# A change to a kernel

A Trainium2 kernel in raw Bass. Each change is traced through the code before it is run; then its result is given, and at the end why.

## The inputs

From the reference program:

~~~python
kernel_name = 'mk_flamingo_gated_d1_seqx_r4_69a3da'
~~~

The reference program's inputs, by name, type and shape:

~~~text
x: float32 [8, 256, 1024]
ctx_4096: float32 [8, 256, 1024]
g_xattn: float32 [1]
g_ffn: float32 [1]
L0_xattn_Wt: float32 [256, 256]
L0_xattn_Wp: float32 [256, 256]
L0_xattn_Wg: float32 [256, 256]
L0_xattn_Wz: float32 [256, 32]
L0_xattn_gn_w: float32 [256]
L0_xattn_gn_b: float32 [256]
L0_ffn_A_w: float32 [512, 1024]
L0_ffn_B_w: float32 [1024, 512]
L0_ffn_Wq_w: float32 [16, 1024]
L0_ffn_keys: float32 [64, 16]
~~~

## The kernel

This version passes the check below. Parts that the changes do not touch are left out, as marked.

~~~python
import concourse.bass as bass
from concourse import mybir
from contextlib import ExitStack
import math
def flamingo_block(nc, x, ctx, xT, cT, wt, wzT, wpT, wg, aT, bT, wq, keysT, norms, out):
    f32 = mybir.dt.float32
    f32r = mybir.dt.float32r
    ALU = mybir.AluOpType
    ACT = mybir.ActivationFunctionType
    NB, T, P, D = x.shape
    C = T * P
    HALF = 512
    NH = D // HALF
    GROUP = 32
    GPT = P // GROUP
    NN = aT.shape[2]
    RD, NE = keysT.shape
    RANK = NN // NE
    KD = D // P
    KN = NN // P
    KH = KD // 2
    ZC = NN + NE
    ZH = ZC // 2
    E0 = ZH // RANK
    E1 = NE - E0
    EPS = 1e-5
    FFN_SCALE = 32 / 16
    TAKEN = -3.0e38
    USES = T * NH
    N_LOTS = KD + KN * NH
    with ExitStack() as stack:
        def sb(name, shape, dt=f32):
            return stack.enter_context(nc.sbuf_tensor(name, shape, dt))
# ... lines 34 to 38 left out
        def sem(name):
            return stack.enter_context(nc.semaphore(name))
        def sems(name, n):
            return [sem(f"{name}{i}") for i in range(n)]
        A_hi, A_lo, A_raw = split("A", [P, KD, ZC])
        with nc.sbuf_tensor("xT_first", [P, KD, C], f32) as xT_first, nc.sbuf_tensor("cT_first", [P, KD, C], f32) as cT_first:
# ... lines 45 to 48 left out
        Wg_sb = sb("Wg_sb", [P, T, C])
        x_sb, c_sb = sb("x_sb", [P, T, D]), [sb(f"c_sb{i}", [P, T, D]) for i in range(2)]
        c_hi, c_lo = sb("c_hi", [P, T, D], f32r), sb("c_lo", [P, T, D], f32r)
        xT_hi, xT_lo, xT_raw = split("xT", [P, KD, C])
        cT_hi, cT_lo, cT_raw = split("cT", [P, KD, C])
        uw = [sb(f"uw{i}", [P, T, D]) for i in range(2)]
        hT_hi, hT_lo = sb("hT_hi", [P, T, KD * P], f32r), sb("hT_lo", [P, T, KD * P], f32r)
        zg_sb = sb("zg_sb", [P, NN])
        zT_hi, zT_lo = sb("zT_hi", [P, T, KN * P], f32r), sb("zT_lo", [P, T, KN * P], f32r)
# ... lines 58 to 63 stand in the diff
        gnw_t, gnb_t = sb("gnw_t", [P, T]), sb("gnb_t", [P, T])
        x_st, x_mv = sb("x_st", [P, T, NH * 6]), sb("x_mv", [P, T, 2])
        x_ve, x_rs, neg_x = sb("x_ve", [P, T]), sb("x_rs", [P, T]), sb("neg_x", [P, T])
        c_sum, beta = sb("c_sum", [P, T]), sb("beta", [P, T])
        u_st, u_mv, neg_u = sb("u_st", [P, T, NH * 6]), sb("u_mv", [P, T, 2]), sb("neg_u", [P, T])
        w_sq, w_ve, w_rs = sb("w_sq", [P, T]), sb("w_ve", [P, T]), sb("w_rs", [P, T])
        u_dev = sb("u_dev", [P, T])
        att_var, va = sb("att_var", [P, 2 * T]), sb("va", [P, 2 * T])
        att, a2 = sb("att", [P, T]), sb("a2", [P, T])
        y_ve, y_rs = sb("y_ve", [P, T]), sb("y_rs", [P, T])
        slope, kappa, kappa0 = sb("slope", [P, T]), sb("kappa", [P, T]), sb("kappa0", [P, T])
# ... lines 75 to 78 left out
        flat0 = uw[0][:, :, :].rearrange("p t d -> p (t d)")
        wt_nat = flat0[:, 0:HALF].rearrange("p (t c) -> p t c", t=T)
# ... lines 81 to 86 stand in the diff
                return A_hi[:, j, 0:NN], A_lo[:, j, 0:NN], A_raw[:, j, 0:NN]
            h, i = divmod(j - KD, KN)
            cols = slice(h * HALF, (h + 1) * HALF)
            return B_hi[:, i, cols], B_lo[:, i, cols], B_raw[:, i, cols]
        z_ps = [stack.enter_context(nc.psum_tensor(f"z_ps{i}", [P, HALF], f32)) for i in range(2)]
        t_ps = [stack.enter_context(nc.psum_tensor(f"t_ps{i}", [P, HALF], f32)) for i in range(2)]
        w_ps = [stack.enter_context(nc.psum_tensor(f"w_ps{i}", [P, HALF], f32)) for i in range(4)]
# ... lines 94 to 115 left out
        x_var, x_rstd, beta_done, x_shifted, c_scaled, xt_done = (
            sem("x_var"), sem("x_rstd"), sem("beta_done"), sem("x_shifted"), sem("c_scaled"), sem("xt_done"))
        gram_done, cb_done, cb_s, M_fixed, M_hi_s, M_lo_s = (
            sem("gram_done"), sem("cb_done"), sem("cb_s"), sem("M_fixed"), sem("M_hi_s"), sem("M_lo_s"))
        u_done, u_mean, u_copied, u_stats = sem("u_done"), sem("u_mean"), sem("u_copied"), sem("u_stats")
        n_done, mean_sum, mean_read, att_rows, u_rows = (
            sem("n_done"), sem("mean_sum"), sem("mean_read"), sem("att_rows"), sem("u_rows"))
        va_sum, va_read, y_var, y_rstd = sem("va_sum"), sem("va_read"), sem("y_var"), sem("y_rstd")
        w_done, w_squared, w_rstd, kappa_done, res_done = (
            sem("w_done"), sem("w_squared"), sem("w_rstd"), sem("kappa_done"), sem("res_done"))
        hT_done, hT_hi_s, hT_lo_s = sem("hT_done"), sem("hT_hi_s"), sem("hT_lo_s")
        z_done, max_done, exp_done, zg_done = sem("z_done"), sem("max_done"), sem("exp_done"), sem("zg_done")
# ... lines 128 to 133 stand in the diff
        def from_second(n, t):
            return T * (n - 1) + t + 1
        def from_third(n, h):
            return NH * (n - 2) + h + 1
        def per_use(n, k):
            return USES * n + k + 1
        def half_of(h):
            return slice(h * KH, (h + 1) * KH)
        def use(k):
# ... lines 143 to 155 stand in the diff
                for h in range(NH):
                    if n >= 2 and h == 0:
                        sp.wait_ge(gram_done, per_tile(n - 1, T - 1))
                    sp.dma_start(xT_raw[:, half_of(h), :], xT[n][:, half_of(h), :]).then_inc(xT_in[h], 16)
                    sp.dma_start(cT_raw[:, half_of(h), :], cT[n][:, half_of(h), :]).then_inc(cT_in[h], 16)
            def load_first_transposes():
                for h in range(NH):
                    sp.dma_start(xT_first[:, half_of(h), :], xT[0][:, half_of(h), :]).then_inc(first_xT_in[h], 16)
                    sp.dma_start(cT_first[:, half_of(h), :], cT[0][:, half_of(h), :]).then_inc(first_cT_in[h], 16)
            def load_x(n):
                for t in range(T):
                    if n > 0:
                        sp.wait_ge(xt_done, per_tile(n - 1, t))
# ... lines 169 to 175 stand in the diff
                for h in range(NH):
                    cols = slice(h * HALF, (h + 1) * HALF)
                    sp.dma_start(c_sb[0][:, :, cols],
                                 ctx[0].rearrange("t p d -> p t d")[:, :, cols]).then_inc(c_in[h], 16)
            def load_lot(j):
                source = aT[j] if j < KD else bT[(j - KD) % KN][:, (j - KD) // KN * HALF:((j - KD) // KN + 1) * HALF]
                sp.dma_start(lot(j)[2], source).then_inc(lot_in[j], 16)
            def store(n, t):
                sp.wait_ge(out_added, per_use(n, NH * t + NH - 1))
                sp.dma_start(out[n, t], uw[n % 2][:, t, :]).then_inc(stored[t], 16)
# ... lines 186 to 190 left out
            sp.dma_start(Wp_raw[:, :, :], wpT).then_inc(wp_in, 16)
            sp.dma_start(Wg_sb[:, :, :], wg).then_inc(wg_in, 16)
# ... lines 193 to 196 left out
            load_x(1)
            for j in range(KD + KN, N_LOTS):
# ... lines 199 to 212 stand in the diff
                sp.dma_start(out[NB - 1, t][:, cols], uw[(NB - 1) % 2][:, t, cols]).then_inc(stored[t], 16)
            for t in range(T):
                sp.wait_ge(stored[t], 16 * (NB - 1 + NH))
        @block.gpsimd
        def _(pool):
            pool.memset(ident[:, :], 0.0).then_inc(pool_set, 1)
# ... lines 219 to 244 left out
            def cT_low(h, n):
                transposes_low(h, n, cT_hi, cT_lo, cT_raw, cT_hi_s, cT_lo_s)
            def c_low(n):
                for t in range(T):
                    pool.wait_ge(c_hi_s, per_tile(n, t))
                    for cols in pieces():
                        last = pool.tensor_tensor(c_lo[:, t, cols], c_sb[n % 2][:, t, cols],
                                                  c_hi[:, t, cols].bitcast(f32), ALU.subtract)
                    last.then_inc(c_lo_s, 1)
            def x_shift(n):
                pool.wait_ge(beta_done, n + 1)
                for t in range(T):
                    pool.tensor_scalar(x_sb[:, t, :], x_sb[:, t, :], 1.0, beta[:, t:t + 1], ALU.mult,
                                       ALU.add).then_inc(x_shifted, 1)
            def x_add(n):
                for t in range(T):
                    pool.wait_ge(c_scaled, per_tile(n, t))
                    for cols in pieces():
                        last = pool.tensor_tensor(c_sb[n % 2][:, t, cols], c_sb[n % 2][:, t, cols], x_sb[:, t, cols],
                                                  ALU.add)
                    last.then_inc(xt_done, 1)
            def x_root(n):
                pool.wait_ge(x_var, n + 1)
                pool.tensor_tensor(x_rs[:, :], x_ve[:, :], minus_half[:, :], ALU.pow).then_inc(x_rstd, 1)
            def y_root(n):
                pool.wait_ge(y_var, n + 1)
                pool.tensor_tensor(y_rs[:, :], y_ve[:, :], minus_half[:, :], ALU.pow).then_inc(y_rstd, 1)
            def w_root(n):
                pool.wait_ge(w_squared, per_tile(n, T - 1))
                step(pool.tensor_tensor(w_ve[:, :], w_sq[:, :], eps[:, :], ALU.add))
                settle()
                pool.tensor_tensor(w_rs[:, :], w_ve[:, :], minus_half[:, :], ALU.pow).then_inc(w_rstd, 1)
            x_root(0)
            x_add(0)
            lot_low(0)
            lot_low(1)
            y_root(0)
            pool.wait_ge(w_done, per_tile(0, T - 1))
            for j in range(KH + 1, KD):
# ... lines 284 to 290 left out
            x_root(1)
            x_add(1)
            y_root(1)
            pool.wait_ge(w_done, per_tile(1, T - 1))
            xT_low(0, 2)
            cT_low(0, 2)
# ... lines 297 to 315 stand in the diff
            act.dma_start(wq_sb, wq).then_inc(wq_in, 16)
            act.dma_start(keys_sb, keysT).then_inc(keys_in, 16)
            act.dma_start(norms_sb[:, :], norms).then_inc(norms_in, 16)
            def xT_high(h, n):
                act.wait_ge(xT_in[h], 16 * n)
                act.activation(xT_hi[:, half_of(h), :], xT_raw[:, half_of(h), :], ACT.Copy).then_inc(xT_hi_s, 1)
            def cT_high(h, n):
                act.wait_ge(cT_in[h], 16 * n)
                act.activation(cT_hi[:, half_of(h), :], cT_raw[:, half_of(h), :], ACT.Copy).then_inc(cT_hi_s, 1)
            def c_high(t, n):
# ... lines 326 to 328 left out
                elif n > 1:
                    act.wait_ge(u_done, per_use(n - 1, USES - 1))
# ... lines 331 to 335 left out
                act.activation(c_hi[:, t, :], c_sb[n % 2][:, t, :], ACT.Copy,
                               accum_out=c_sum[:, t:t + 1]).then_inc(c_hi_s, 1)
            def cb_copy(n):
# ... lines 339 to 345 stand in the diff
                    act.activation(att_var[:, T + t:T + t + 1], u_dev[:, t:t + 1], ACT.Identity, scale=u_dev[:, t:t + 1],
                                   bias=u_mv[:, t, 1:2]).then_inc(u_rows, 1)
            def M_high(n):
                act.wait_ge(x_rstd, n + 1)
                for t in range(T):
                    act.wait_ge(M_fixed, per_tile(n, t))
                    act.activation((M_first if n == 0 else M_hi)[:, t, :], gram_bank(n, t)[:, 0:C], ACT.Copy,
                                   scale=x_rs[:, t:t + 1]).then_inc(M_hi_s, 1)
            def u_copy(n):
                for k in u_uses(n):
                    t, cols = use(k)
                    if k % NH == 0:
                        act.wait_ge(u_mean, u_tile(n, t))
                        if n > 1:
# ... lines 360 to 367 stand in the diff
                    if n > 0:
                        act.wait_ge(w_squared, per_tile(n, t) - 1)
                    act.activation(squares, uw[n % 2][:, t, :], ACT.Square, scale=1.0 / math.sqrt(D),
                                   accum_out=w_sq[:, t:t + 1]).then_inc(w_squared, 1)
            def hT_high(t, n):
                for g in range(2):
                    act.wait_ge(hT_done, per_use(n, 2 * t + g))
                    act.activation(hT_hi[:, t, g * HALF:(g + 1) * HALF], t_ps[g][:, :],
                                   ACT.Copy).then_inc(hT_hi_s, 1)
            def offsets(n):
                act.wait_ge(w_done, per_tile(n, 0))
                for t in range(T):
                    act.activation(kappa0[:, t:t + 1], beta[:, t:t + 1], ACT.Identity, scale=-1.0,
                                   bias=gnb_t[:, t:t + 1]).then_inc(kappa0_done, 1)
                act.wait_ge(kappa0_done, per_tile(n, T - 1))
                for t in range(T):
                    act.activation(kappa[:, t:t + 1], u_dev[:, t:t + 1], ACT.Identity, scale=slope[:, t:t + 1],
                                   bias=kappa0[:, t:t + 1]).then_inc(kappa_done, 1)
            def residual(n):
                act.wait_ge(kappa_done, per_tile(n, T - 1))
                act.wait_ge(w_squared, per_tile(n, T - 1))
                act.wait_ge(hT_done, per_use(n, USES - 1))
                for t in range(T):
                    act.activation(uw[n % 2][:, t, :], uw[n % 2][:, t, :], ACT.Identity,
                                   bias=kappa[:, t:t + 1]).then_inc(res_done, 1)
# ... lines 393 to 401 left out
            def exps(t, n):
                act.wait_ge(max_done, per_tile(n, t))
                act.activation(gate_space(t, n)[0], sc[:, :], ACT.Exp, bias=neg_max[:, 0:1]).then_inc(exp_done, 1)
            def zT_high(t, n):
                act.wait_ge(zT_done, per_tile(n, t))
                act.activation(zT_hi[:, t, :], t_ps[0][:, :], ACT.Copy).then_inc(zT_hi_s, 1)
# ... lines 408 to 451 left out
            xT_high(0, 2)
            cT_high(0, 2)
            xT_high(1, 2)
            hT_high(0, 1)
            cT_high(1, 2)
# ... lines 457 to 484 stand in the diff
            exps(1, NB - 1)
            zT_high(1, NB - 1)
        @block.vector
        def _(dve):
# ... lines 489 to 498 left out
            def x_plus_ctx(n):
                dve.wait_ge(c_lo_s, from_second(n, T - 1))
                for t in range(T):
                    dve.wait_ge(x_shifted, per_tile(n - 2, t))
                    dve.scalar_tensor_tensor(c_sb[n % 2][:, t, :], c_sb[n % 2][:, t, :], tg[:, 0:1], x_sb[:, t, :],
                                             ALU.mult, ALU.add).then_inc(xt_done, 1)
# ... lines 505 to 515 left out
            def x_stats(n):
                for t in range(T):
                    x_row_stats(t, n)
                x_moments(n)
            def minus_means(n):
                dve.wait_ge(c_hi_s, per_tile(n, T - 1))
                if n > 0:
                    dve.wait_ge(kappa_done, per_tile(n - 1, T - 1))
                dve.scalar_tensor_tensor(beta[:, :], c_sum[:, :], ntg[:, 0:1], x_mv[:, :, 0],
                                         ALU.mult, ALU.subtract).then_inc(beta_done, 1)
            def gram_fix(n):
                dve.wait_ge(cb_s, n + 1)
                settle()
                for t in range(T):
                    dve.wait_ge(gram_done, per_tile(n, t))
                    dve.scalar_tensor_tensor(gram_bank(n, t)[:, 0:C], cb_sb[:, :], neg_x[:, t:t + 1], gram_bank(n, t)[:, 0:C],
                                             ALU.mult, ALU.add).then_inc(M_fixed, 1)
            def M_low(n):
                for t in range(T):
                    dve.wait_ge(M_hi_s, per_tile(n, t))
                    dve.scalar_tensor_tensor(M_lo[:, t, :], gram_bank(n, t)[:, 0:C], x_rs[:, t:t + 1],
                                             M_hi[:, t, :].bitcast(f32), ALU.mult, ALU.subtract).then_inc(M_lo_s, 1)
            def u_statistics(n):
                for t in u_tiles(n):
                    for h in range(NH):
                        k = NH * t + h
                        dve.wait_ge(u_done, u_use(n, k))
                        step(dve.bn_stats(u_st[:, t, 6 * h:6 * h + 6], w_ps[k][:, :]))
                    settle()
                    instruction = dve.bn_aggr(u_mv[:, t, :], u_st[:, t, :])
                    instruction.then_inc(u_stats, 1)
                    dve.wait_ge(u_stats, u_tile(n, t))
                    dve.tensor_scalar(neg_u[:, t:t + 1], u_mv[:, t, 0:1], -1.0, None, ALU.mult).then_inc(u_mean, 1)
            def att_reduce(n):
                dve.wait_ge(n_done, n + 1)
# ... lines 551 to 559 stand in the diff
                dve.tensor_tensor(u_dev[:, :], u_mv[:, :, 0], t_ps[1][:, 0:T], ALU.subtract).then_inc(mean_read, 1)
                if n >= 2:
                    dve.wait_ge(mean_read, n + 1)
                    step(dve.tensor_tensor(a2[:, :], u_dev[:, :], u_dev[:, :], ALU.mult))
                    settle()
                    dve.tensor_tensor(att_var[:, T:2 * T], a2[:, :], u_mv[:, :, 1], ALU.add).then_inc(u_rows, T)
            def slopes(n, meanwhile=None):
                dve.wait_ge(va_sum, n + 1)
                dve.tensor_copy(va[:, :], t_ps[1][:, 0:2 * T]).then_inc(va_read, 1)
# ... lines 569 to 574 left out
                for t in range(T):
                    last = dve.tensor_scalar(y_ve[:, t:t + 1], a2[:, t:t + 1], va[:, T + t:T + t + 1], EPS,
                                             ALU.mult, ALU.add)
                last.then_inc(y_var, 1)
                if meanwhile:
                    meanwhile()
                dve.wait_ge(y_rstd, n + 1)
                step(dve.tensor_tensor(slope[:, :], att[:, :], y_rs[:, :], ALU.mult))
                settle()
            def first_w(k):
                t, cols = use(k)
                dve.wait_ge(u_copied, per_use(0, k))
                dve.wait_ge(xt_done, per_tile(0, t))
                dve.scalar_tensor_tensor(uw[0][:, t, cols], uw[0][:, t, cols], slope[:, t:t + 1],
                                         c_sb[0][:, t, cols], ALU.mult, ALU.add).then_inc(
                                             w_done if k % NH == NH - 1 else w_half, 1)
            def w_tiles(n):
                for t in range(T):
                    dve.wait_ge(u_copied, u_use(n, NH * t + NH - 1))
                    dve.wait_ge(xt_done, per_tile(n, t))
                    dve.scalar_tensor_tensor(uw[n % 2][:, t, :], uw[n % 2][:, t, :], slope[:, t:t + 1],
                                             c_sb[n % 2][:, t, :], ALU.mult, ALU.add).then_inc(w_done, 1)
            def hT_low(t, n, halves=range(2)):
                for g in halves:
                    at = (slice(None), t, slice(g * HALF, (g + 1) * HALF))
# ... lines 600 to 605 stand in the diff
                                  ALU.subtract).then_inc(zT_lo_s, 1)
            def gate(t, n):
# ... lines 608 to 623 left out
                step(dve.scalar_tensor_tensor(eg[:, :], sc2[:, :], TAKEN, ex, ALU.is_equal, ALU.mult,
                                              accum_out=g_sum[:, :]))
                settle()
                step(dve.reciprocal(g_rec, g_sum[:, :]))
# ... lines 628 to 637 stand in the diff
                        banks[i][:, 0:k * RANK].rearrange("p (e r) -> p e r", r=RANK), g_scale[:, :],
                        eg[:, e:e + k].unsqueeze(2).to_broadcast([P, k, RANK]), ALU.mult, ALU.mult)
                last.then_inc(zg_done, 1)
            def add_out(k, n):
                t, cols = use(k)
                dve.wait_ge(res_done, per_tile(n, t))
                dve.wait_ge(out_done, per_use(n, k))
# ... lines 645 to 648 left out
            for g in range(GPT):
                rows = slice(g * GROUP, g * GROUP + GROUP)
# ... lines 651 to 702 left out
            hT_low(0, 1)
            add_out(2, 0)
# ... lines 705 to 731 stand in the diff
            gate(1, NB - 1)
            add_out(0, NB - 1)
            zT_low(1, NB - 1)
            for k in range(1, USES):
                add_out(k, NB - 1)
        @block.tensor
        def _(pe):
            def whole_gram(n, between={}):
                rows, columns = ((xT_first, cT_first), (xT_raw, cT_raw))[n]
# ... lines 741 to 754 left out
            def gram(n):
                for t in range(T):
                    pe.wait_ge(out_added, per_use(n - 2, t))
                    for k in range(KD):
                        if k % KH == 0 and t == 0:
                            pe.wait_ge(xT_lo_s, from_third(n, k // KH))
                            pe.wait_ge(cT_lo_s, from_third(n, k // KH))
                        for a, c in ((xT_hi, cT_hi), (xT_hi, cT_lo), (xT_lo, cT_hi)):
                            last = pe.matmul(gram_bank(n, t)[:, 0:C], a[:, k, t * P:(t + 1) * P], c[:, k, :],
                                             start=(k == 0 and a is xT_hi and c is cT_hi),
                                             stop=(k == KD - 1 and a is xT_lo))
# ... lines 766 to 775 stand in the diff
                pe.wait_ge(wu_s, 1)
                for k in range(USES):
                    t, cols = use(k)
                    if t == 0:
                        pe.wait_ge(c_in[k], 16)
                    for c in range(T):
                        last = pe.matmul(w_ps[k][:, :], Wu_first[:, c, t * P:(t + 1) * P], c_sb[0][:, c, cols],
                                         start=(c == 0), stop=(c == T - 1))
                    last.then_inc(u_done, 1)
# ... lines 785 to 792 stand in the diff
                    if n == 1:
# ... lines 794 to 799 stand in the diff
                        for w, v in ((Wu_hi, c_hi), (Wu_hi, c_lo), (Wu_lo, c_hi)):
                            last = pe.matmul(w_ps[k][:, :], w[:, c, rows], v[:, c, cols],
                                             start=(c == 0 and w is Wu_hi and v is c_hi),
                                             stop=(c == T - 1 and w is Wu_lo))
                    last.then_inc(u_done, 1)
                    if i in between:
                        between[i]()
            def first_n():
                pe.wait_ge(wp_in, 16)
                pe.wait_ge(M_hi_s, per_tile(0, T - 1))
                for t in range(T):
                    for c in range(T):
                        last = pe.matmul(z_ps[0][:, t * C:(t + 1) * C], Wp_raw[:, c, t * P:(t + 1) * P],
                                         M_first[:, c, :], start=(c == 0), stop=(c == T - 1))
                last.then_inc(n_done, 1)
            def n_product(n):
                pe.wait_ge(M_lo_s, from_second(n, T - 1))
# ... lines 817 to 827 stand in the diff
            def group_means(n):
                pe.wait_ge(u_stats, per_tile(n, T - 1))
                pe.wait_ge(cb_s, n + 1)
                pe.matmul(t_ps[1][:, 0:T], group_mean[:, :], u_mv[:, :, 0], start=True,
                          stop=True).then_inc(mean_sum, 1)
            def group_att_var(n):
                pe.wait_ge(att_rows, per_tile(n, T - 1))
                pe.wait_ge(u_rows, per_tile(n, T - 1))
                pe.matmul(t_ps[1][:, 0:2 * T], group_mean[:, :], att_var[:, :], start=True,
                          stop=True).then_inc(va_sum, 1)
            def hT(t, n):
                for g in range(2):
                    if n == 0 and g == 0:
                        pe.wait_ge(w_half, t + 1)
                    else:
                        pe.wait_ge(w_done, per_tile(n, t))
                    if t > 0:
                        pe.wait_ge(hT_lo_s, per_use(n, g))
                    elif g == 0 and n > 0:
# ... lines 847 to 858 stand in the diff
                    if n == 0 and t == 0 and not low:
                        by_dve = range(2, KH + 1)
                        pe.wait_ge(lot_lo_s if k in by_dve else lot_lo_p,
                                   k - 1 if k in by_dve else k + 1 if k < 2 else k - len(by_dve) + 1)
                    for w in (A_hi,) if low else (A_hi, A_lo):
                        for i in range(2):
                            last = pe.matmul(banks[i][:, 0:ZH], (hT_lo if low else hT_hi)[:, t, k * P:k * P + P],
# ... lines 866 to 869 left out
                last.then_inc(z_done, 1)
            def zT(t, n):
                pe.wait_ge(zg_done, per_tile(n, t))
                if t == 0:
                    pe.wait_ge(hT_lo_s, per_use(n, USES - NH))
# ... lines 875 to 881 stand in the diff
                pe.wait_ge(zT_hi_s, per_tile(n, t))
                if n + 1 < NB:
                    pe.wait_ge(u_copied, u_use(n + 1, k))
                for j in range(KN):
                    if n == 0 and t == 0:
                        pe.wait_ge(lot_lo_p, KH + 1 + KN * k + j + 1)
# ... lines 888 to 931 left out
            group_means(1)
            out_product(0, 0)
            n_product(1)
            zT(1, 0)
            out_product(1, 0, {1: lambda: group_att_var(1)})
# ... lines 937 to 957 stand in the diff
            z_product(1, last_n, {(KD - 2, 0): lambda: zT(0, last_n)})
            out_product(0, last_n)
            out_product(1, last_n, {2: lambda: zT(1, last_n)})
            out_product(2, last_n)
            out_product(3, last_n)
def kernel(**inputs):
    import numpy as np
    import concourse.bacc as bacc
# ... lines 966 to 971 stand in the diff
    wz = np.asarray(inputs["L0_xattn_Wz"])
    wzT = np.zeros((128, 2, 128), np.float32)
# ... lines 974 to 981 left out
    laid = {
        "x": x.reshape(8, 2, 128, 1024),
        "ctx": ctx.reshape(8, 2, 128, 1024),
        "xT": columns(x),
        "cT": columns(ctx),
        "wt": rows(np.asarray(inputs["L0_xattn_Wt"])),
# ... lines 988 to 996 stand in the diff
    nc = bacc.Bacc("TRN2", target_bir_lowering=False, num_devices=1)
    arrays, views = {}, []
    for name in laid:
        a = np.ascontiguousarray(laid[name])
# ... lines 1001 to 1006 left out
~~~

## The check

Each version is built for the chip and then run in the instruction-level simulator with its race detector on. The run must end, and the outputs must be finite and agree with the reference within bounds. A version can fail by a data race, a semaphore race, a deadlock, NaN or inf, wrong values, a read of memory that it has not written, or a refusal by the build. The simulator fills memory that was never written with NaN and refuses most reads of bytes that still belong to an earlier tile.

## Change 1, to the kernel above

~~~diff
--- before.py
+++ after.py
@@ -58,6 +58,8 @@
         M_hi, M_lo = sb("M_hi", [P, T, C], f32r), sb("M_lo", [P, T, C], f32r)
         cb_sb, products = sb("cb_sb", [P, C]), sb("products", [P, T, C])
         stage = sb("stage", [P, D + NE])
+        w_scratch = nc.dram_tensor("w_scratch", (T, P, D), f32).ap()
+        z_scratch = nc.dram_tensor("z_scratch", (T, P, NN), f32).ap()
         ident, group_mean = sb("ident", [P, P]), sb("group_mean", [P, P])
         minus_half, eps = sb("minus_half", [P, T]), sb("eps", [P, T])
         norms_sb, tg, tg2, ntg = sb("norms_sb", [P, 2 + 2 * T]), sb("tg", [P, 2]), sb("tg2", [P, 1]), sb("ntg", [P, 1])
@@ -81,6 +83,7 @@
         wz_sb = flat0[:, HALF:HALF + T * P].rearrange("p (t o) -> p t o", t=T)
         wq_sb, keys_sb = stage[0:RD, 0:D], stage[0:RD, D:D + NE]
         Wu_first = products
+        z_turned = products[:, :, :].rearrange("p t c -> p (t c)")
         M_first = zg_sb[:, :].rearrange("p (t c) -> p t c", t=T)
         def lot(j):
             if j < KD:
@@ -128,6 +131,7 @@
         zT_done, zT_hi_s, zT_lo_s = sem("zT_done"), sem("zT_hi_s"), sem("zT_lo_s")
         out_done, out_added = sem("out_done"), sem("out_added")
         kappa0_done, w_half = sem("kappa0_done"), sem("w_half")
+        w_out, w_back, z_out, z_back = sems("w_out", T), sems("w_back", T), sems("z_out", T), sems("z_back", T)
         block = stack.enter_context(nc.Block())
         def per_tile(n, t):
             return T * n + t + 1
@@ -143,13 +147,23 @@
             t, h = divmod(k, NH)
             return t, slice(h * HALF, (h + 1) * HALF)
         def u_tiles(n):
-            return (1, 0) if n == 1 else range(T)
+            return (1, 0) if n > 0 else range(T)
         def u_uses(n):
             return [NH * t + h for t in u_tiles(n) for h in range(NH)]
         def u_tile(n, t):
             return per_tile(n, list(u_tiles(n)).index(t))
         def u_use(n, k):
             return per_use(n, u_uses(n).index(k))
+        def turned_h(n):
+            return n >= 2
+        def turned_z(t, n):
+            return 1 <= n < NB - 1 and not (t == 1 and n == NB - 2)
+        def n_bank(n):
+            return z_ps[0] if n < 2 else t_ps[0]
+        def cb_bank(n):
+            return t_ps[1] if n < 3 else z_ps[1]
+        def parts(a):
+            return a.rearrange("p (c j) -> p j c", c=P)
         @block.sync
         def _(sp):
             def load_transposes(n):
@@ -169,7 +183,9 @@
                     sp.dma_start(x_sb[:, t, :], x[n, t]).then_inc(x_in[t], 16)
             def load_c(n):
                 for t in range(T):
-                    if n > 1:
+                    if n > 1 and turned_h(n - 2):
+                        sp.wait_ge(hT_done, per_use(n - 2, NH * t + 1))
+                    elif n > 1:
                         sp.wait_ge(w_done, per_tile(n - 2, t))
                     sp.dma_start(c_sb[n % 2][:, t, :], ctx[n, t]).then_inc(c_in[n % 2 * T + t], 16)
             def load_first_c():
@@ -199,14 +215,49 @@
                 load_lot(j)
             load_transposes(1)
             load_c(2)
-            for b in range(NB - 1):
-                if b + 2 < NB:
-                    load_transposes(b + 2)
-                    load_x(b + 2)
-                if b + 3 < NB:
-                    load_c(b + 3)
-                for t in range(T):
-                    store(b, t)
+            def back(scratch, i):
+                return scratch.rearrange("(g r) (i d) -> i r g d", g=4, i=4)[i]
+            def turn_z(t, n):
+                sp.wait_ge(zg_done, per_tile(n, t))
+                sp.dma_start(z_scratch[t], zg_sb[:, :]).then_inc(z_out[t], 16)
+                sp.wait_ge(z_out[t], 16 * n)
+                if t > 0:
+                    sp.wait_ge(zT_done, per_tile(n, t - 1))
+                elif n > 1:
+                    sp.wait_ge(zT_done, per_tile(n - 1, T - 1))
+                for i in range(4):
+                    sp.dma_start(z_turned[32 * i:32 * i + 32, :].rearrange("r (g d) -> r g d", g=4),
+                                 back(z_scratch[t], i)).then_inc(z_back[t], 16)
+            def turn_w(n):
+                for t in range(T):
+                    sp.wait_ge(w_done, per_tile(n, t))
+                    sp.dma_start(w_scratch[t], uw[n % 2][:, t, :]).then_inc(w_out[t], 16)
+                for t in range(T):
+                    sp.wait_ge(w_out[t], 16 * (n - 1))
+                    for i in range(4):
+                        sp.dma_start(c_sb[n % 2][32 * i:32 * i + 32, t, :].rearrange("r (g d) -> r g d", g=4),
+                                     back(w_scratch[t], i)).then_inc(w_back[t], 16)
+            load_transposes(2)
+            load_x(2)
+            load_c(3)
+            for t in range(T):
+                store(0, t)
+            for b in range(1, NB - 1):
+                m = b + 1
+                if b > 1 and m + 1 < NB:
+                    load_x(m + 1)
+                turn_z(0, b)
+                if b == 1:
+                    load_transposes(m + 1)
+                    load_x(m + 1)
+                turn_w(m)
+                if turned_z(1, b):
+                    turn_z(1, b)
+                store(b, 0)
+                if m + 2 < NB:
+                    load_c(m + 2)
+                    load_transposes(m + 2)
+                store(b, 1)
             for k in range(USES):
                 t, cols = use(k)
                 sp.wait_ge(out_added, per_use(NB - 1, k))
@@ -297,19 +348,27 @@
             xT_low(1, 2)
             w_root(1)
             cT_low(1, 2)
+            x_root(2)
+            c_low(2)
+            x_shift(2)
             for m in range(2, NB):
-                x_root(m)
-                c_low(m)
-                x_shift(m)
                 if m + 1 < NB:
                     xT_low(0, m + 1)
                     cT_low(0, m + 1)
-                y_root(m)
+                if m == 2:
+                    y_root(m)
                 if m + 1 < NB:
                     xT_low(1, m + 1)
+                    cT_low(1, m + 1)
+                if m > 2:
+                    y_root(m)
+                if m + 1 < NB:
+                    pool.wait_ge(w_done, per_tile(m, T - 1))
+                    c_low(m + 1)
                 w_root(m)
                 if m + 1 < NB:
-                    cT_low(1, m + 1)
+                    x_root(m + 1)
+                    x_shift(m + 1)
         @block.scalar
         def _(act):
             act.dma_start(wz_sb, wzT).then_inc(wz_in, 16)
@@ -339,7 +398,7 @@
                 act.wait_ge(cb_done, n + 1)
                 if n > 0:
                     act.wait_ge(M_fixed, per_tile(n - 1, T - 1))
-                act.activation(cb_sb[:, :], t_ps[1][:, 0:C], ACT.Copy).then_inc(cb_s, 1)
+                act.activation(cb_sb[:, :], cb_bank(n)[:, 0:C], ACT.Copy).then_inc(cb_s, 1)
             def u_variance(n):
                 act.wait_ge(mean_read, n + 1)
                 for t in range(T):
@@ -360,8 +419,8 @@
                             act.wait_ge(stored[t], 16 * (n - 1))
                     act.activation(uw[n % 2][:, t, cols], w_ps[k][:, :], ACT.Identity,
                                    bias=neg_u[:, t:t + 1]).then_inc(u_copied, 1)
-            def w_square(n):
-                for t in range(T):
+            def w_square(n, tiles=range(T)):
+                for t in tiles:
                     act.wait_ge(w_done, per_tile(n, t))
                     unused = (zT_hi, zT_lo)[t][:, :, :].rearrange("p t n -> p (t n)")
                     squares = unused if n == 0 else stage[:, 0:D]
@@ -457,28 +516,44 @@
             w_square(1)
             hT_high(1, 1)
             offsets(1)
+            def transposes_high(n):
+                for h in range(NH):
+                    xT_high(h, n)
+                    cT_high(h, n)
             for b in range(1, NB - 1):
-                m, nn = b + 1, b + 2
-                for t in range(T):
-                    c_high(t, m)
-                residual(b)
-                exps(0, b)
-                cb_copy(m)
-                M_high(m)
+                m = b + 1
+                if b == 1:
+                    for t in range(T):
+                        c_high(t, m)
+                    residual(b)
+                    exps(0, b)
+                    cb_copy(m)
+                    M_high(m)
+                    u_copy(m)
+                    transposes_high(m + 1)
+                else:
+                    if m + 1 < NB:
+                        transposes_high(m + 1)
+                    residual(b)
+                    exps(0, b)
+                    u_copy(m)
+                if m + 1 < NB:
+                    for t in range(T):
+                        c_high(t, m + 1)
                 zT_high(0, b)
+                w_square(m, (0,))
                 exps(1, b)
-                if nn < NB:
-                    xT_high(0, nn)
-                    cT_high(0, nn)
-                u_copy(m)
-                zT_high(1, b)
-                if nn < NB:
-                    xT_high(1, nn)
-                    cT_high(1, nn)
-                w_square(m)
+                w_square(m, (1,))
+                offsets(m)
+                if not turned_z(1, b):
+                    zT_high(1, b)
                 hT_high(0, m)
                 hT_high(1, m)
-                offsets(m)
+                if turned_z(1, b):
+                    zT_high(1, b)
+                if m + 1 < NB:
+                    cb_copy(m + 1)
+                    M_high(m + 1)
             residual(NB - 1)
             exps(0, NB - 1)
             zT_high(0, NB - 1)
@@ -551,9 +626,9 @@
                 if n == 0:
                     dve.wait_ge(wu_lo_s, 1)
                 for t in range(T):
-                    last = dve.tensor_tensor_reduce(out=products[:, t, :], in0=z_ps[0][:, t * C:(t + 1) * C],
-                                                    in1=Wg_sb[:, t, :], scale=1.0, scalar=0.0, op0=ALU.mult,
-                                                    op1=ALU.add, accum_out=att_var[:, t:t + 1])
+                    rows = n_bank(n)[:, t * C:(t + 1) * C]
+                    last = dve.tensor_tensor_reduce(out=rows, in0=rows, in1=Wg_sb[:, t, :], scale=1.0, scalar=0.0,
+                                                    op0=ALU.mult, op1=ALU.add, accum_out=att_var[:, t:t + 1])
                     last.then_inc(att_rows, 1)
             def group_deviation(n):
                 dve.wait_ge(mean_sum, n + 1)
@@ -600,6 +675,18 @@
                     dve.wait_ge(hT_hi_s, per_use(n, 2 * t + g))
                     dve.tensor_tensor(hT_lo[at], t_ps[g][:, :], hT_hi[at].bitcast(f32),
                                       ALU.subtract).then_inc(hT_lo_s, 1)
+            def hT_turn(t, n):
+                dve.wait_ge(w_back[t], 64 * (n - 1))
+                rows = c_sb[n % 2][:, t, :].rearrange("p (g c j) -> p g j c", g=4, c=32)
+                for g in range(NH):
+                    dve.transpose(t_ps[g][:, :].rearrange("p (j g r) -> p g j r", j=4, g=4),
+                                  rows[:, :, g * 4:g * 4 + 4, :]).then_inc(hT_done, 1)
+                hT_low(t, n)
+            def zT_turn(t, n):
+                dve.wait_ge(z_back[t], 64 * n)
+                dve.transpose(t_ps[0][:, :].rearrange("p (j g r) -> p g j r", j=4, g=4),
+                              z_turned.rearrange("p (g c j) -> p g j c", g=4, c=32)).then_inc(zT_done, 1)
+                zT_low(t, n)
             def zT_low(t, n):
                 dve.wait_ge(zT_hi_s, per_tile(n, t))
                 dve.tensor_tensor(zT_lo[:, t, :], t_ps[0][:, :], zT_hi[:, t, :].bitcast(f32),
@@ -628,10 +715,11 @@
                 settle()
                 step(dve.tensor_scalar(g_scale[:, :], g_rec, w_rs[:, t:t + 1], None, ALU.mult))
                 settle()
-                if t > 0:
-                    dve.wait_ge(zT_done, per_tile(n, t - 1))
-                elif n > 0:
-                    dve.wait_ge(zT_done, per_tile(n - 1, T - 1))
+                before = (t - 1, n) if t > 0 else (T - 1, n - 1)
+                if turned_z(*before):
+                    dve.wait_ge(z_out[before[0]], 16 * before[1])
+                elif before[1] >= 0:
+                    dve.wait_ge(zT_done, per_tile(before[1], before[0]))
                 for i, (e, k) in enumerate(((0, E0), (E0, E1))):
                     last = dve.scalar_tensor_tensor(
                         zg_sb[:, e * RANK:(e + k) * RANK].rearrange("p (e r) -> p e r", r=RANK),
@@ -705,27 +793,39 @@
             add_out(3, 0)
             x_stats(2)
             hT_low(1, 1)
+            minus_means(2)
             for b in range(1, NB - 1):
                 m = b + 1
-                if m > 2:
-                    x_stats(m)
-                minus_means(m)
-                gate(0, b)
-                gram_fix(m)
-                M_low(m)
-                zT_low(0, b)
-                x_plus_ctx(m)
-                gate(1, b)
-                u_statistics(m)
+                if b == 1:
+                    gate(0, b)
+                    gram_fix(m)
+                    M_low(m)
+                    u_statistics(m)
+                    x_plus_ctx(m)
+                else:
+                    x_plus_ctx(m)
+                    gate(0, b)
+                    u_statistics(m)
                 att_reduce(m)
                 group_deviation(m)
-                slopes(m, lambda: zT_low(1, b))
+                slopes(m, lambda: zT_turn(0, b))
                 w_tiles(m)
+                gate(1, b)
                 add_out(0, b)
+                if m + 1 < NB:
+                    x_stats(m + 1)
+                    minus_means(m + 1)
+                if not turned_z(1, b):
+                    zT_low(1, b)
                 add_out(1, b)
-                hT_low(0, m)
+                hT_turn(0, m)
+                hT_turn(1, m)
+                if turned_z(1, b):
+                    zT_turn(1, b)
+                if m + 1 < NB:
+                    gram_fix(m + 1)
+                    M_low(m + 1)
                 add_out(2, b)
-                hT_low(1, m)
                 add_out(3, b)
             gate(0, NB - 1)
             zT_low(0, NB - 1)
@@ -766,10 +866,12 @@
                     last.then_inc(gram_done, 1)
             def ctx_sums(n):
                 pe.wait_ge(c_hi_s, per_tile(n, T - 1))
-                if n > 0:
+                if n >= 3:
+                    pe.wait_ge(zg_done, per_tile(n - 2, T - 1))
+                elif n > 0:
                     pe.wait_ge(hT_lo_s, per_use(n - 1, USES - 1))
                 for t in range(T):
-                    last = pe.transpose(t_ps[1][:, t * P:(t + 1) * P], c_sum[:, t:t + 1].to_broadcast([P, P]),
+                    last = pe.transpose(cb_bank(n)[:, t * P:(t + 1) * P], c_sum[:, t:t + 1].to_broadcast([P, P]),
                                         ident[:, :])
                 last.then_inc(cb_done, 1)
             def first_u():
@@ -785,8 +887,6 @@
             def u_product(n, between={}):
                 if n == 1:
                     pe.wait_ge(wu_lo_s, 1)
-                else:
-                    pe.wait_ge(M_lo_s, from_second(n, T - 1))
                 for i, k in enumerate(u_uses(n)):
                     t, cols = use(k)
                     rows = slice(t * P, t * P + P)
@@ -794,6 +894,8 @@
                         pe.wait_ge(u_copied, u_use(0, k))
                     elif k >= T:
                         pe.wait_ge(out_added, per_use(n - 2, k))
+                    else:
+                        pe.wait_ge(M_lo_s, from_second(n, k))
                     for c in range(T):
                         if i == 0:
                             pe.wait_ge(c_lo_s, from_second(n, c))
@@ -817,11 +919,12 @@
                 if n == 1:
                     pe.wait_ge(wp_lo_s, 1)
                 else:
-                    pe.wait_ge(zg_done, per_tile(n - 1, T - 1))
+                    pe.wait_ge(hT_lo_s, per_use(n - 1, USES - 1))
+                    pe.wait_ge(zT_lo_s, per_tile(n - 2, T - 1))
                 for t in range(T):
                     for c in range(T):
                         for w, v in ((Wp_hi, M_hi), (Wp_hi, M_lo), (Wp_lo, M_hi)):
-                            last = pe.matmul(z_ps[0][:, t * C:(t + 1) * C], w[:, c, t * P:(t + 1) * P], v[:, c, :],
+                            last = pe.matmul(n_bank(n)[:, t * C:(t + 1) * C], w[:, c, t * P:(t + 1) * P], v[:, c, :],
                                              start=(c == 0 and w is Wp_hi and v is M_hi),
                                              stop=(c == T - 1 and w is Wp_lo))
                 last.then_inc(n_done, 1)
@@ -847,12 +950,16 @@
                         pe.wait_ge(zT_lo_s, per_tile(n - 1, T - 1))
                     elif g == 1:
                         pe.wait_ge(va_read, n + 1)
+                    rows = parts(uw[n % 2][:, t, :])
                     for k in range(4):
-                        d = (4 * g + k) * P
-                        last = pe.transpose(t_ps[g][:, k * P:k * P + P], uw[n % 2][:, t, d:d + P], ident[:, :])
+                        last = pe.transpose(t_ps[g][:, k * P:k * P + P], rows[:, 4 * g + k, :], ident[:, :])
                     last.then_inc(hT_done, 1)
             def z_product(t, n, between={}):
                 banks = z_banks(t, n)
+                if t > 0 and 0 < n < NB - 1:
+                    pe.wait_ge(zg_done, per_tile(n, t - 1))
+                if t == 0 and 2 <= n < NB - 1:
+                    pe.wait_ge(cb_s, n + 2)
                 for k, low in ((g * KH + i, low) for g in range(2) for low in range(2) for i in range(KH)):
                     if k % KH == 0:
                         pe.wait_ge(hT_lo_s if low else hT_hi_s, per_use(n, 2 * t + k // KH))
@@ -875,7 +982,7 @@
                 else:
                     pe.wait_ge(zT_lo_s, per_tile(n, t - 1))
                 for k in range(KN):
-                    last = pe.transpose(t_ps[0][:, k * P:k * P + P], zg_sb[:, k * P:k * P + P], ident[:, :])
+                    last = pe.transpose(t_ps[0][:, k * P:k * P + P], parts(zg_sb[:, :])[:, k, :], ident[:, :])
                 last.then_inc(zT_done, 1)
             def out_product(k, n, between={}):
                 t, cols = use(k)
@@ -937,21 +1044,23 @@
             out_product(2, 0)
             hT(0, 1)
             out_product(3, 0)
+            z_product(0, 1, {(KH - 1, 0): lambda: hT(1, 1)})
+            gram(2)
+            ctx_sums(2)
             for b in range(1, NB - 1):
                 m = b + 1
-                z_product(0, b, {(KH - 1, 0): lambda: hT(1, 1)} if b == 1 else {})
-                gram(m)
-                ctx_sums(m)
-                zT(0, b)
-                z_product(1, b)
+                if b > 1:
+                    z_product(0, b)
                 u_product(m)
                 n_product(m)
-                zT(1, b)
-                group_means(m)
-                out_product(0, b, {2: lambda: group_att_var(m)})
-                out_product(1, b)
-                out_product(2, b, {2: lambda: hT(0, m)})
-                out_product(3, b, {2: lambda: hT(1, m)})
+                z_product(1, b, {(0, 0): lambda: group_means(m), (1, 1): lambda: group_att_var(m)})
+                out_product(0, b)
+                out_product(1, b, {} if turned_z(1, b) else {2: lambda: zT(1, b)})
+                if m + 1 < NB:
+                    gram(m + 1)
+                    ctx_sums(m + 1)
+                out_product(2, b)
+                out_product(3, b)
             last_n = NB - 1
             z_product(0, last_n)
             pe.wait_ge(out_added, per_use(last_n - 1, USES - 1))
@@ -966,6 +1075,8 @@
     from concourse.bass_utils import run_bass_kernel_spmd
     def rows(a):
         return a.reshape(2, 128, -1).transpose(1, 0, 2)
+    def blocks(a):
+        return a.reshape(128, a.shape[0] // 128, -1).transpose(1, 0, 2)
     def columns(a):
         return a.transpose(0, 2, 1).reshape(a.shape[0], 8, 128, 256).transpose(0, 2, 1, 3)
     x, ctx = np.asarray(inputs["x"]), np.asarray(inputs["ctx_4096"])
@@ -988,9 +1099,9 @@
         "wzT": wzT,
         "wpT": rows(np.asarray(inputs["L0_xattn_Wp"]).T),
         "wg": rows(np.asarray(inputs["L0_xattn_Wg"])),
-        "aT": np.asarray(inputs["L0_ffn_A_w"]).T.reshape(8, 128, 512),
-        "bT": np.asarray(inputs["L0_ffn_B_w"]).T.reshape(4, 128, 1024),
-        "wq": np.asarray(inputs["L0_ffn_Wq_w"]),
+        "aT": blocks(np.asarray(inputs["L0_ffn_A_w"]).T),
+        "bT": blocks(np.asarray(inputs["L0_ffn_B_w"]).T),
+        "wq": blocks(np.asarray(inputs["L0_ffn_Wq_w"]).T).reshape(1024, 16).T,
         "keysT": np.asarray(inputs["L0_ffn_keys"]).T,
         "norms": norms,
     }
~~~

### Trace

1. The hunks, in diff order.
 - Setup: DRAM `w_scratch` and `z_scratch`, alias `z_turned` over `products`, semaphores `w_out`, `w_back`, `z_out`, `z_back`, helpers `turned_h`, `turned_z`, `n_bank`, `cb_bank`, `parts`; `u_tiles` becomes (1, 0) for every n > 0.
 - SP: a new wait in `load_c`, then `turn_z`, `turn_w` and a new loop order.
 - Pool: `c_low`, `x_root` and `x_shift` move one block ahead, with a `w_done` wait before `c_low(m + 1)`.
 - ACT: `cb_copy` reads `cb_bank`, `w_square` takes a tile list, the loop is reordered.
 - DVE: `att_reduce` in place in PSUM, `hT_turn`, `zT_turn`, new waits in `gate`, a loop with `w_tiles(m)` ahead of `gate(1, b)`.
 - PE: waits in `ctx_sums`, `u_product`, `n_product` and `z_product`, transposes through `parts`, a new loop.
 - Host: `blocks` permutes `aT`, `bT` and `wq`.

2. Is the layout right? `back(w_scratch[t], i)` puts w[32g+r, 256i+d] at partition 32i+r, column 256g+d. `hT_turn` views d as 8c+j, and the 32x32 transpose gives partition 32i+c, column (j, g, r) = w[32g+r, 8(32i+c)+j]. PE's `parts` puts feature 8p+j on partition p of block j. `blocks` puts row 8p+j at [j][p]. For z, the step is 4: 128i+4c+j = 4(32i+c)+j, which matches `bT`. `wq` becomes (8, 128, 16) → (1024, 16).T, the same order. Values agree.

3. Are the transposes legal? Input is fp32 SBUF and output fp32 PSUM, on VectorE. The Trainium skill's PSUM page lets VectorE write 4-byte dtypes there. Each output is 512 fp32, one bank. Each operand has three free dims. Partitions come from dim 0 only, including the DMA targets `32 * i:32 * i + 32`. DMA touches only SBUF and DRAM.

4. DMA counts. `w_out[t]` is first used at n=2: 16*(2-1)=16; at n=7, 96. `w_back[t]` gets four DMAs, 64 at n=2 and 384 at n=7. `z_out[0]` runs n=1..6, 16 to 96; `z_out[1]` runs 1..5, 16 to 80. `z_back` is 64 to 384, and to 320 for t=1. Each wait is for the whole total issued by then; the next round's DMA follows a `w_done` or `zg_done` that DVE gives only after its own `w_back` or `z_back` wait. That also protects the scratch rows.

5. Is `z_turned` overwritten early? `turn_z(1, n)` waits `zT_done` for (n, 0), the transpose that read it, and `turn_z(0, n)` for n > 1 waits for (n-1, 1). At n=1 the old contents are `Wu_first`; `dve.wait_ge(wu_lo_s, 1)` in `att_reduce(0)` and the later `zg_done` cover its users.

6. Is `c_sb` reused safely? `turn_w(n)` writes after `w_done(n, t)`, which follows the `w_tiles` read. `load_c(n)` waits `hT_done` at 4(n-2)+2t+2, the second transpose of that tile. `residual` rewrites `uw` only after all `hT_done`, behind `w_back` and `w_out`. This closes.

7. PSUM banks. `n_product(3)` writes `t_ps[0]` after `hT_lo_s(2, 3)` and `zT_lo_s(1, 1)`, so both prior readers are finished. `att_reduce` then works there, and `zT_turn(0, b)` follows on DVE. `group_means` uses `t_ps[1]` after the same `hT_lo_s`. `ctx_sums(3)` writes `z_ps[1]` after `zg_done(1, 1)`, and the next `z_product(0, 2)` waits `cb_s` at 4, the copy for n=3. `gram(3)` takes its banks after `out_added(1, 0)` and `(1, 1)`. `gram_bank` and `z_banks` have their definitions left out; the printed waits are consistent.

8. Is there a cycle at b=1? Pool needs `cT_low(0, 3)` before `y_root(2)`. SP issues `load_transposes(3)` after `turn_z(0, 1)`, which waits `zg_done(1, 0)` and `z_out[0]` of its own store. `load_x(3)` needs `xt_done(2)`, which DVE gives before `slopes(2)`. ACT reaches `transposes_high(3)` after `u_copy(2)`. No cycle.

9. At b=3 (m=4), PE runs z(0,3), u(4), n(4), then z(1,3) with `group_means(4)` and `group_att_var(4)`. DVE runs `gate(0,3)`, statistics, reductions, then `slopes`. Neither waits for a later item. At b=6, `turned_z(1, 6)` is false; PE does `zT(1, 6)` in `out_product(1, 6)`, ahead of DVE's `zT_low(1, 6)`. `gate(0, 7)` waits `zT_done` 14. This closes too.

10. DVE's `w_tiles(m)` formerly came after `gate(1, b)` and now comes before it. What did that order protect? `gate` reads the single buffer `w_rs`: `dve.tensor_scalar(g_scale[:, :], g_rec, w_rs[:, t:t + 1], None, ALU.mult)`. Pool's `w_root(m)` writes all of it: `pool.tensor_tensor(w_rs[:, :], w_ve[:, :], minus_half[:, :], ALU.pow)`. In the old order `w_squared(m)` needed `w_done(m)`, which DVE gave after the gate.

11. Take b=1, m=2 in the new order. DVE issues `w_tiles(2)`, which brings `w_done` to 6, then `gate(1, 1)`, which must read block 1's `w_rs[:, 1]`. ACT does `w_square(2, (0,))`, `exps(1, 1)` (waits `max_done` 4), then `w_square(2, (1,))`, which waits `w_done` 6 and `w_squared` 5. It raises `w_squared` to 6. Pool waits `w_done` 6, does `c_low(3)`, and `w_root(2)` waits `w_squared` 6 and writes `w_rs`.

12. Does anything put that write after the gate's read? The chain from DVE to Pool passes through `max_done`, posted before `exps(1, 1)`, whereas the `w_rs` read follows that exponential, the masked sum and the reciprocal. `exp_done` goes towards DVE and returns nothing. `w_done` precedes the gate. `c_hi_s(3)` comes from ACT before `exps(1, 1)`. `zg_done(1, 1)` would prove the read, but neither `w_square`, `c_low` nor `w_root` waits on it. Pool's `settle` serves its own step. The full `w_root` is printed. The Trainium skill's architecture page says the engines run in parallel and synchronise only through semaphores.

13. Could timing hide it? The ACT square over 1024 columns gives the DVE read some slack, so old and new values may not actually mix. That is elapsed time, with no semaphore order. The same pair recurs for every b from 1 to 6.

14. Other effects of that move: `slope` and `beta` are covered by `kappa_done` in `minus_means(m + 1)`. `c_lo` is covered by Pool's new `w_done` wait. Whether `stage` meets `gate_space` is in lines left out, and nothing rests on it.

15. Ranking: layout, counts, banks and progress close. The one open pair is Pool's write of `w_rs` for block m against DVE's read for tile 1 of block m-1, first at m=2, unordered on every schedule. The forecast is a data race, with a remaining chance that the elapsed time hides it.

Verdict before the run: it fails with a data race (chance of passing: 17 in 100).

### Result

The version failed with a data race.

~~~text
RaceCondition: Single-core race (core 0)
READ(uw0) without proper synchronization with prior op WRITE(uw0) which is DVE instruction #47, but this READ is only synchronized with DVE instructions through #46.
Prior Instruction I-1254 : DVE TensorScalarPtr wait:S[xt_done]>=1 out=[dt.float32@uw0_set+512:[[2048, 128], [1, 512]]] in=[dt.float32@uw0_set+512:[[2048, 128], [1, 512]], dt.float32@slope_set:[[2, 128], [1, 1]], dt.float32@c_sb0_set+512:[[2048, 128], [1, 512]]] op0=AluOpType.mult reverse0=False op1=AluOpType.add reverse1=False apply_transpose=False is_tensor_scalar_addr=False is_scalar_tensor_tensor=True is_tensor_tensor_scan=False negate_second_output=False  update:S[w_done]++1
Current Instruction I-2491 :  PE Matmult wait:S[w_half]>=1 out=[dt.float32@t_ps0_set:[[512, 128], [1, 128]]] in=[dt.float32@ident_set:[[128, 128], [1, 128]], dt.float32@uw0_set:[[2048, 128], [8, 128]]] start_tensor_calc=True stop_tensor_calc=True is_transpose=True tile_size=(128, 128) tile_position=(0, 0) 
  F
~~~

## Trying a fix

The message says PE's transpose I-2491 reads uw0 after waiting w_half>=1, ordered only through DVE #46. The unproven write is DVE #47, I-1254: tile 0's second half (+512), which posts w_done. The new `parts` view makes the read [8, 128], spanning columns 0 to 1016, whereas the former first group stayed in columns 0 to 511. `w_half` therefore no longer proves all operands, for either tile; both groups need `w_done`. Replacing the branch in `hT` cures every such read; `zT` already waits for a whole tile.

The moved `w_tiles(m)` drops another order, found in steps 10 to 12: Pool may rewrite `w_rs` before `gate(1, m - 1)` reads it. A `zg_done` wait of 2m ahead of `w_root(m)` supplies it, since that gate's output follows the read.

~~~diff
--- before.py
+++ after.py
@@ -366,4 +366,5 @@
                     pool.wait_ge(w_done, per_tile(m, T - 1))
                     c_low(m + 1)
+                pool.wait_ge(zg_done, per_tile(m - 1, T - 1))
                 w_root(m)
                 if m + 1 < NB:
@@ -941,8 +942,5 @@
             def hT(t, n):
                 for g in range(2):
-                    if n == 0 and g == 0:
-                        pe.wait_ge(w_half, t + 1)
-                    else:
-                        pe.wait_ge(w_done, per_tile(n, t))
+                    pe.wait_ge(w_done, per_tile(n, t))
                     if t > 0:
                         pe.wait_ge(hT_lo_s, per_use(n, g))
~~~

For block 0, `w_done` reaches 1 or 2 only after both halves, and DVE #46 and #47 are adjacent, so tile 0 adds no cycle. The Pool wait needs `gate(1, m - 1)`, which uses earlier roots and lows and not `w_root(m)`, so it should close too. The remaining risk is a later fault in left-out lines, chiefly whether `gate_space` meets the squares in `stage`, or another missing order in the new loop. Chance of passing: 60 in 100.

The patched version failed with a data race.

~~~text
RaceCondition: Single-core race (core 0)
WRITE(t_ps0) without proper synchronization with prior op READ(t_ps0) which is DVE instruction #196, but this WRITE is only synchronized with DVE instructions through #195.
Prior Instruction I-1556 : DVE TensorTensor wait:S[hT_hi_s]>=9 out=[dt.float32r@hT_lo_set:[[2048, 128], [1, 512]]] in=[dt.float32@t_ps0_set:[[512, 128], [1, 512]], dt.float32@hT_hi_set:[[2048, 128], [1, 512]]] op=AluOpType.subtract  update:S[hT_lo_s]++1
Current Instruction I-1560 : DVE StreamTranspose wait:S[w_back1]>=64 out=[dt.float32@t_ps0_set:[[512, 128], [32, 4], [128, 4], [1, 32]]] in=[dt.float32@c_sb0_set+1024:[[2048, 128], [256, 4], [1, 4], [8, 32]]]  update:S[hT_done]++1
~~~

### A second try, on top of the first

The first try cured the `uw0` race; this message is another fault, hidden by it. The prior read is `hT_low(0, 2)`, DVE #196: `hT_hi_s>=9` is 4*2+0+1. The write is the first transpose of `hT_turn(1, 2)` into `t_ps0`. It waits `w_back1>=64`, which stems from the earlier `w_tiles`, so DVE is proven only through #195. The change moved PE's transposes to DVE without `hT`'s `hT_lo_s` wait; queue order does not replace it. The repair restores it per bank, as 4n+g+1.

Two siblings share the slip. `zT_turn(1, b)` rewrites `t_ps0` after `hT_low(1, m)`, so it needs 4(b+1)+3. `hT_turn(0, 7)` follows `zT_low(1, 6)`, needing `zT_lo_s` of 14; for turned tiles that wait would deadlock.

~~~diff
--- before.py
+++ after.py
@@ -681,4 +681,8 @@
                 rows = c_sb[n % 2][:, t, :].rearrange("p (g c j) -> p g j c", g=4, c=32)
                 for g in range(NH):
+                    if t > 0:
+                        dve.wait_ge(hT_lo_s, per_use(n, g))
+                    elif g == 0 and not turned_z(T - 1, n - 1):
+                        dve.wait_ge(zT_lo_s, per_tile(n - 1, T - 1))
                     dve.transpose(t_ps[g][:, :].rearrange("p (j g r) -> p g j r", j=4, g=4),
                                   rows[:, :, g * 4:g * 4 + 4, :]).then_inc(hT_done, 1)
@@ -686,4 +690,6 @@
             def zT_turn(t, n):
                 dve.wait_ge(z_back[t], 64 * n)
+                if t > 0:
+                    dve.wait_ge(hT_lo_s, per_use(n + 1, NH * t))
                 dve.transpose(t_ps[0][:, :].rearrange("p (j g r) -> p g j r", j=4, g=4),
                               z_turned.rearrange("p (g c j) -> p g j c", g=4, c=32)).then_inc(zT_done, 1)
~~~

Every new wait names an increment that DVE issues earlier in its own order, so none can close a cycle. `zT_turn(0, b)` needs nothing: `va_sum` follows `att_rows`, which orders the earlier bank users. `hT_turn(0, m)` is behind `w_done` for the readers before `w_tiles`. Left-out lines remain the risk, above all `gate_space` against `stage`, and a further same-engine reuse in the reordered loop. Chance of passing: 66 in 100.

The patched version passed the check.

The run confirms the last patch; the patched version was not run on a chip. It cures the faults. Block 0's first transposes wait for both halves, giving up the half-tile overlap. The `w_rs` wait and the two sibling waits were never tested alone. "so DVE is proven only through #195" is misderived: `w_back1` reaches back only to `w_tiles`; `hT_low`'s `hT_hi_s` wait for group 1 proves #195.

## Why change 1 failed

Two rules decide the case, both from the messages: a read must be synchronised with every earlier write of its bytes by another engine, and a DVE write with DVE's own earlier reads of its bytes. Before the change, contiguous 128-column blocks fitted the `w_half` wait, and PE's `hT` waited `hT_lo_s` before it reused a bank. A chip could be harmed by the first fault too (not run): the Trainium skill's architecture page says engines run in parallel and unsynchronised access is a real hazard.

The trace in hindsight. The forecast of a data race was right. The cause it named is not the one reported: steps 10 to 12 turned on `w_rs`, while the first message names `uw0`. Step 2 described the strided `parts` reads but never set them against `first_w` and `w_half`. Step 15 is false: "The one open pair" overlooks the `uw0` pair and the bank reuse on DVE. Step 7 rests `zT_turn` on "follows on DVE", which is queue order and proves no completion; for `zT_turn(0, b)` it is `va_sum`, after `att_rows`, that orders the pair. Steps 7 and 15 also close the banks without examining `hT_turn`, which the second run reported, nor `zT_turn(1, b)` against `hT_low`. The `w_rs` doubt is not settled by the runs, since both tries carried a wait for it; the printed lines support it. Steps 7 and 14 touch left-out lines.

To carry over. When a change turns contiguous reads into strided ones, recompute the columns of each read and compare them with what every partial-completion semaphore certifies, including in first-block code that the diff leaves untouched. When it moves work to another engine, carry over the waits that guarded buffer reuse, or show that another wait already orders the same pair, as `va_sum` does for `zT_turn(0, b)`.
